# A change to a kernel

A Trainium2 kernel in raw Bass. Each change is traced through the code before it is run; then its result is given, and at the end why.

## The inputs

From the reference program:

~~~python
kernel_name = 'mk_prb_d2_jaxref_r4_67f8dc'
~~~

The reference program's inputs, by name, type and shape:

~~~text
L0_attn_x: float32 [4, 1024, 512]
L0_attn_l_q1: float32 [8]
L0_attn_l_k1: float32 [8]
L0_attn_l_q2: float32 [8]
L0_attn_l_k2: float32 [8]
L0_attn_wq: float32 [1024, 512]
L0_attn_wk: float32 [1024, 512]
L0_attn_wv: float32 [512, 512]
L0_attn_wo: float32 [512, 512]
L0_ffn_W1: float32 [2048, 512]
L0_ffn_W2: float32 [512, 2048]
L0_ffn_W3: float32 [2048, 512]
L1_attn_Wr: float32 [512, 512]
L1_attn_Wf: float32 [512, 512]
L1_attn_Wc: float32 [512, 512]
L1_attn_Wo: float32 [512, 512]
L1_attn_ln_scale: float32 [512]
L1_ffn_router_w: float32 [64, 512]
L1_ffn_w_gate: float32 [64, 512, 192]
L1_ffn_w_up: float32 [64, 512, 192]
L1_ffn_w_down: float32 [64, 192, 512]
~~~

## The kernel

This version passes the check below. Parts that the changes do not touch are left out, as marked.

~~~python
import concourse.bass as bass
from concourse import mybir
from collections import deque
from contextlib import ExitStack
import math
import numpy as np
F32 = mybir.dt.float32
F32R = mybir.dt.float32r
BF16 = mybir.dt.bfloat16
I32 = mybir.dt.int32
ALU = mybir.AluOpType
ACT = mybir.ActivationFunctionType
AX = mybir.AxisListType
P = 128
D = 512
KT = D // P
S = 1024
NT = S // P
# ... lines 19 to 21 left out
E = 64
TOPK = 8
CAP = 128
# ... lines 25 to 29 left out
MASKED = -1e30
ROW = D + E
# ... lines 32 to 35 left out
def hadamard_w2(nc, W2T, had, w2p):
    NC = HID // P
    PIECES = 4
# ... lines 39 to 42 left out
    with ExitStack() as ctx:
        def sb(name, shape, dt=F32):
            return ctx.enter_context(nc.sbuf_tensor(name, shape, dt))
        def sem(name):
            return ctx.enter_context(nc.semaphore(name))
# ... lines 48 to 55 left out
        s_in, s_c, s_h = [sem(f"had_in{i}") for i in range(PIECES)], sem("had_const"), sem("had_hr")
        s_sum, s_dif, s_dif2 = sem("had_sum"), sem("had_dif"), sem("had_dif_pool")
# ... lines 58 to 164 left out
def layer0(nc, x, wqk, wvT, woT, lam, w1T, w3T, w2p, ident_d, mask_d, v_d, split_d, rec_w, ln_scale, gates_d, mv_d, x2, batches):
    STEPS = HEADS * NT
# ... lines 167 to 169 left out
    with ExitStack() as ctx:
        def sb(name, shape, dt=F32):
            return ctx.enter_context(nc.sbuf_tensor(name, shape, dt))
        def pb(name, shape):
            return ctx.enter_context(nc.psum_tensor(name, shape, F32))
        def sem(name):
            return nc.alloc_semaphore(name)
# ... lines 177 to 185 left out
        w1 = sb("w_gate", [P, 2, 2, KT, P], F32R)
        w3 = sb("w_up", [P, 2, 2, KT, P], F32R)
        w2 = sb("w_down", [P, 4, 2, D], F32R)
# ... lines 189 to 197 left out
        Y = sb("layer_sum", [P, NT, D])
        OT = sb("outT", [P, 2 * P])
        ident = sb("ident_sb", [P, P])
        fold = sb("fold", [P, DH])
        identb = sb("identb", [P, P], BF16)
        mask = sb("maskb", [P, P], BF16)
# ... lines 204 to 210 left out
        sums = sb("exp_sums", [P, 16, 2])
# ... lines 212 to 220 left out
        s_c, s_cast, s_half_set, s_prime, s_fold = (sem("z_" + n) for n in ("const", "cast", "half", "prime", "fold"))
# ... lines 222 to 233 left out
        s_scf, s_max, s_exp = sem("z_sc_filled"), sem("z_max"), sem("z_exp")
# ... lines 235 to 366 left out
        def both(v):
# ... lines 368 to 402 left out
        with nc.Block() as block:
            @block.sync
            def _(sp):
# ... lines 406 to 418 left out
                def load_halves(v):
                    kind, b, a, c = v
                    first = piece[kind, 0, a, c]
                    sem_, count = halves_stored(v)
# ... lines 423 to 511 left out
            def _(dve):
# ... lines 513 to 544 left out
                        ins = dve.scalar_tensor_tensor(Q[:, r, 1, c], gbank("P", b, h, q), 0.125,
                                                       Q[:, r, 0, c].bitcast(F32), ALU.mult, ALU.subtract)
                    else:
                        ins = dve.tensor_tensor(K[:, r, 1, c], gbank("P", b, h, q), K[:, r, 0, c].bitcast(F32), ALU.subtract)
                    ins.then_inc(s_gbfree, 1)
                for b, i, hb, s in phases():
# ... lines 551 to 556 left out
                    if b is not None:
# ... lines 558 to 562 left out
                        if g is not None:
                            h = g // 4
                            dve.wait_ge(s_ox, b * GROUPS + g + 1)
                            if h % 2 == 0:
                                at = (b, 16 * (h // 2) + g % 4 * 2 + 1, 2) if h else (b - 1, STEPS + g % 4 * 2 + 1, 2)
# ... lines 568 to 581 left out
                                dve.scalar_tensor_tensor(hf[:, u % 2, :], sg[:, :], 1.0, gbank("GU", b, i), ALU.add, ALU.mult)\
# ... lines 583 to 586 left out
                                dve.tensor_tensor(hf[:, u % 2, :], hf[:, u % 2, :], gbank("GU", b, i), ALU.mult)\
# ... lines 588 to 710 left out
            def _(act):
# ... lines 712 to 745 left out
                for b, i, hb, s in phases():
# ... lines 747 to 770 left out
                    if b is not None:
# ... lines 772 to 780 left out
                        if pair_at(i):
                            at = (b, i - 1) if i % 16 else (b, i - 9) if i > 16 else (b - 1, STEPS + 7)
# ... lines 783 to 819 left out
            def _(pe):
# ... lines 821 to 840 left out
                def gate_up(b, i):
                    u = i // 2
                    m, half = unit(u)
# ... lines 844 to 893 left out
                def scores(b, i):
# ... lines 895 to 898 left out
                    done = b * STEPS + i - (1 if 1 <= j < 4 else 0)
# ... lines 900 to 913 left out
                for b, i, hb, s in phases():
# ... lines 915 to 964 left out
                            project(b, *proj_at(i))
# ... lines 966 to 976 stand in the diff
    FP = FE // FJ
# ... lines 978 to 980 left out
    with ExitStack() as ctx:
        def sb(name, shape, dt=F32):
            return ctx.enter_context(nc.sbuf_tensor(name, shape, dt))
        def pb(name, shape):
            return ctx.enter_context(nc.psum_tensor(name, shape, F32))
        def sem(name):
            return nc.alloc_semaphore("y_" + name)
        PP = pb("proj_ps", [P, 2, D])
        TT = pb("rows_ps", [P, 2, D])
        XP = pb("xt_ps", [P, D])
# ... lines 991 to 997 stand in the diff
        W_fc = sb("w_fc", [P, 2, 2, 2, KT, P], F32R)
        W_r = sb("w_r", [P, 2, 2, KT, P], F32R)
        xT = [sb("t_xT_hi", [P, KT, S], F32R), sb("t_xT_lo", [P, KT, S], F32R)]
        F = sb("forget", [P, 2, GC, S])
        C = sb("cell", [P, 2, GC, S])
        FU = sb("forget_up", [P, GC, S])
        diff = sb("scan_diff", [P, GC, S // 2])
        R = sb("read_gate", [P, KT, S])
        Z = sb("gated", [P, 2, 2, KT, P], F32R)
# ... lines 1007 to 1013 stand in the diff
        mv = sb("t_mv", [P, batches, NT, 2])
# ... lines 1015 to 1034 stand in the diff
        wgu = sb("e_gate_up", [P, 2, 2, KT * FE])
        wd = sb("e_down", [FP, 2, FJ * D])
        xg = sb("e_rows", [P, XG, ROW])
        eT = sb("e_xT", [P, 2, D])
        sg = sb("e_silu", [P, 2, FE])
        hm = sb("e_hidden", [P, 2, FE])
# ... lines 1041 to 1047 stand in the diff
        s_tst = [[sem(f"xn_stored{p}_{t}") for t in range(NT)] for p in range(2)]
        s_mv_in, s_var, s_root, s_shift, s_xn = (sem(n) for n in ("mv_in", "var", "root", "shift", "xn"))
        s_again = [sem(f"xn_again{t}") for t in range(4)]
# ... lines 1051 to 1059 stand in the diff
        s_sq, s_sqs, s_ms, s_mean, s_msq, s_rroot = (sem(n) for n in ("square", "sq_sum", "ms", "mean", "msq", "rms"))
        s_z, s_zh, s_zl = sem("gated"), sem("gated_high"), sem("gated_low")
# ... lines 1062 to 1066 left out
        def route_ops():
            for b in range(batches):
                for i in range(NT + 1):
# ... lines 1070 to 1087 stand in the diff
        def stream():
            yield ("router",), 0
# ... lines 1090 to 1096 left out
            for o in range(batches + 1):
# ... lines 1098 to 1105 left out
                if o < batches:
                    for w in range(2):
                        for c in range(2):
                            for h in range(2):
# ... lines 1110 to 1117 stand in the diff
                    yield ("sums", o - 1, 1), 0.9
                    yield ("rms", o - 1), 0
                    yield ("zsplit", o - 1, 0), 0
                    yield ("zsplit", o - 1, 1), 0
# ... lines 1122 to 1127 left out
                if o < batches:
# ... lines 1129 to 1140 left out
                    if o == batches - 1:
                        yield ("gap",), 20.0
                        yield ("due", o, 1), 0
        def schedule():
            todo, route = deque(stream()), deque(route_ops())
# ... lines 1146 to 1153 stand in the diff
            while todo or n < E:
                s = len(made)
                e = n if started is not None and s >= started and n < E else None
                items, scan_now, route_now = [], [], []
                if e is not None:
                    n += 1
                left = sum(c for _, c in todo)
                allowed = left / max(1, E - 3 - (n - 1)) if e is not None else 0.0
                dve = 0.9 if e is not None else 0.0
                spent = 0.0
# ... lines 1164 to 1170 stand in the diff
                        forced = v[1:] not in done
                        assert (v[1], v[2]) in done or (v[1], v[2]) in gates_at, v
                        while scans and (v[1], v[2]) not in done:
                            x = scans.popleft()
# ... lines 1175 to 1199 left out
                if gates and (gates[0][0] + gates[0][1] == 0 or previous(gates[0]) in done):
                    gates_at[gates[0]] = s
                    items.append(("gates",) + gates.popleft())
                busy = busy + allowed - spent if e is not None else 0.0
                items += [v for at, v in later if at <= s]
                later = [(at, v) for at, v in later if at > s]
                room = min(room, 1.0) + (min(spent + 6.2 - dve, 5.0) if e is not None else (spent if spent else 3.0) - dve)
                while room > 0:
                    took = False
                    if route:
                        v, cost = route[0]
# ... lines 1211 to 1243 stand in the diff
                        room -= scan_cost(x[2])
                        took = True
                        if x[2] == SCAN_OPS - 1:
                            done[x[0], x[1]] = s
# ... lines 1248 to 1250 left out
                for og in [og for og in done if og in asked and og not in zmul_wait]:
                    zmul_wait[og] = True
# ... lines 1253 to 1258 left out
        for e, items, _, _ in plan:
# ... lines 1260 to 1286 left out
        def level(g, k, odd):
            h = 1 << k
            at = (2 * h if odd else h) - 1
# ... lines 1290 to 1296 left out
        with nc.Block() as block:
            @block.sync
            def _(sp):
# ... lines 1300 to 1305 left out
                def load_fc(o, c):
# ... lines 1307 to 1310 left out
                    sp.dma_start(W_fc[:, c % 2].rearrange("p a b k n -> p (a b k n)").bitcast(F32),
                                 gates_d[c][:, 0:4 * D]).then_inc(s_wfc[c % 2], 16)
                def load_r(o, c):
# ... lines 1314 to 1317 left out
                    sp.dma_start(W_r[:, c % 2].rearrange("p b k n -> p (b k n)").bitcast(F32),
                                 gates_d[c][:, 4 * D:6 * D]).then_inc(s_wr[c % 2], 16)
                def load_again(o, t):
# ... lines 1321 to 1323 left out
                    sp.dma_start(xn[:, t % 4, :], tile_rows(table, TURNS[o], t)[:, 0:D]).then_inc(s_again[t % 4], 16)
# ... lines 1325 to 1329 left out
                def load_down(n):
                    if n >= 2:
                        sp.wait_ge(s_y, n - 1)
                    sp.dma_start(wd[:, n % 2, :], w_down[n].rearrange("(p j) n -> p (j n)", j=FJ)).then_inc(s_wd[n % 2], 16)
                sp.dma_start(mv[:, :, :, :].rearrange("p b t n -> p b (t n)"), mv_d.rearrange("b p n -> p b n")).then_inc(s_mv_in, 16)
                for t in range(NT):
# ... lines 1336 to 1343 stand in the diff
                sp.dma_start(table[T:T + P, :], zero).then_inc(s_pad, 16)
                sp.dma_start(out[T:T + P, :], zero[:, 0:D]).then_inc(s_pad, 16)
                for e, items, _, _ in plan:
# ... lines 1347 to 1351 left out
                    for v in items:
                        if v[0] == "head":
                            b, t = v[1:]
                            sp.wait_ge(s_xn, b * NT + t + 1)
                            sp.dma_start(tile_rows(table, b, t)[:, 0:D], x_tile(b, t)).then_inc(s_tst[b % 2][t], 16)
# ... lines 1357 to 1387 left out
                            load_again(v[1], v[2] + 4)
# ... lines 1389 to 1410 stand in the diff
                                      xT[0][:, :, t * P:(t + 1) * P].bitcast(F32), ALU.subtract).then_inc(s_ttl, 1)
# ... lines 1412 to 1445 left out
                def mean_squares(o):
# ... lines 1447 to 1449 left out
                    dve.tensor_scalar(rms[:, :], MS[:, 0:NT], 1.0 / D, RMS_EPS, ALU.mult, ALU.add).then_inc(s_mean, 1)
# ... lines 1451 to 1455 left out
                def route(v):
                    kind, b = v[0], v[1] if len(v) > 1 else None
                    if kind == "top":
                        i = b * NT + v[2]
                        if v[2] == 0:
                            dve.wait_ge(s_lg, b + 1)
                        if v[2] < NT:
                            dve.max(top[:, i, :], L[:, i, :]).then_inc(s_top, 1)
                        if v[2]:
                            dve.wait_ge(s_top, i)
                            dve.match_replace(rest[:, i - 1, :], top[:, i - 1, :], L[:, i - 1, :], -3.0e38).then_inc(s_rest, 1)
# ... lines 1467 to 1481 stand in the diff
                    if kind == "topsum":
                        dve.wait_ge(s_sum, 2)
                        dve.tensor_reduce(den[:, :], ex[:, :, :], AX.X, ALU.add).then_inc(s_sum, 1)
                    if kind == "den":
                        dve.wait_ge(s_sum, 3)
# ... lines 1487 to 1543 stand in the diff
                        dve.tensor_copy(wt[:, e % 4:e % 4 + 1], xg[:, e % XG, D + e:D + e + 1]).then_inc(s_wt, 1)
                    ahead, cost = 0, 0.0
                    while e is not None and ahead < len(scans) and cost < 1.6:
                        cost += scan_cost(scans[ahead][2])
# ... lines 1548 to 1550 left out
                    if e is not None:
                        dve.wait_ge(s_sg, e + 1)
                        dve.tensor_tensor(hm[:, e % 2, :], sg[:, e % 2, :], GU[:, FE:2 * FE], ALU.mult).then_inc(s_hm, 1)
                    for v in items:
                        if v[0] == "head" and v[1] == batches - 1:
                            low_rows(v, v[2])
                        if v[0] == "keep":
                            b = v[1]
                            dve.wait_ge(s_co, b + 1)
                            dve.tensor_copy(L[:, b * NT:(b + 1) * NT, :], CO[:, :].rearrange("p (t e) -> p t e", e=E)).then_inc(s_lg, 1)
# ... lines 1561 to 1579 left out
            def _(pool):
# ... lines 1581 to 1588 left out
                def gates(o, g):
# ... lines 1590 to 1594 left out
                    for k in range(LV - 1):
# ... lines 1596 to 1599 left out
                        pool.tensor_tensor(FU[:, :, base:base + (S >> (k + 1))], level(g, k, False)[0], level(g, k, True)[0],
                                           ALU.mult).then_inc(s_fl, 1)
# ... lines 1602 to 1607 left out
                def scatter(n):
# ... lines 1609 to 1611 left out
                    pool.indirect_dma_start(out, bass.IndirectOffsetOnAxis(slots[:, n:n + 1], 0), ys[:, n % 3, :], None,
                                            compute_op=ALU.add).then_inc(s_chain, 16)
                for b in range(batches):
                    head_root(b)
                opened = False
# ... lines 1617 to 1623 stand in the diff
                            for t in range(NT):
# ... lines 1625 to 1632 left out
                    for v in items:
                        if v[0] == "router":
                            pool.wait_ge(s_wh, 1)
                            pool.tensor_tensor(rw[:, 1].rearrange("p k n -> p (k n)"), xn[:, 0, :],
# ... lines 1637 to 1643 stand in the diff
                                .then_inc(s_gate, 1)
                        if v[0] == "gates":
                            gates(*v[1:])
                        if v[0] == "square":
                            o, g = v[1:]
                            pool.wait_ge(s_sq, 2 * o + g + 1)
                            pool.tensor_tensor(F[:, g, 0, :], F[:, g, 0, :], F[:, g, 1, :], ALU.add).then_inc(s_sqs, 1)
# ... lines 1651 to 1659 left out
                        if v[0] == "yadd":
# ... lines 1661 to 1664 left out
                            pool.dma_start(tile_rows(out, TURNS[o], 4 * q, 4).rearrange("(t p) n -> p t n", p=P), Y[:, q],
                                           accum_op=ALU.add).then_inc(s_chain, 16)
# ... lines 1667 to 1670 left out
            def _(act):
# ... lines 1672 to 1684 left out
                def item(v):
                    if v[0] == "router":
                        act.wait_ge(s_w, 16)
                        act.activation(rw[:, 0].rearrange("p k n -> p (k n)"), xn[:, 0, :], ACT.Copy).then_inc(s_wh, 1)
# ... lines 1689 to 1696 left out
                    if v[0] == "logit":
# ... lines 1698 to 1701 left out
                        act.activation(Y[0:E, h, 0, :], RT[0:E, :], ACT.Copy).then_inc(s_rows, 1)
# ... lines 1703 to 1708 stand in the diff
                    if v[0] == "turn":
                        high_rows(v, v[2])
                    if v[0] == "proj":
                        _, o, w, c, h = v
                        act.wait_ge(s_ppf, pp[v] + 1)
                        half = slice(h * D, (h + 1) * D)
# ... lines 1715 to 1735 left out
                    if v[0] == "zsplit":
# ... lines 1737 to 1740 left out
                        act.activation(Z[:, t % 2, 0], gated_tile(t), ACT.Copy).then_inc(s_zh, 1)
                    if v[0] == "outp":
                        o, t = v[1:]
# ... lines 1744 to 1750 stand in the diff
                def rows_out(n):
                    act.wait_ge(s_xp, n + 1)
                    act.activation(eT[:, n % 2, :], XP[:, :], ACT.Copy).then_inc(s_eT, 1)
                def y_out(n):
# ... lines 1755 to 1758 left out
                    act.activation(ys[:, n % 3, :], YP[:, :], ACT.Copy, scale=wt[:, n % 4:n % 4 + 1]).then_inc(s_ys, 1)
                act.wait_ge(s_c, 48)
                for e, items, _, _ in plan:
                    if e == 0:
                        rows_out(0)
                    if e is not None:
                        act.wait_ge(s_gu, e + 1)
                        act.activation(sg[:, e % 2, :], GU[:, 0:FE], ACT.Silu).then_inc(s_sg, 1)
# ... lines 1767 to 1778 left out
                y_out(E - 1)
# ... lines 1780 to 1786 stand in the diff
                        pe.wait_ge(*((s_ttl, low[u] + 1) if u in low else (s_tth, tt[u] + 1)))
                    for k in range(KT):
                        ins = pe.transpose(rows_bank(v)[:, k * P:(k + 1) * P], tile[:, k * P:(k + 1) * P], ident[:, :])
# ... lines 1790 to 1797 left out
                def item(v, turned):
# ... lines 1799 to 1802 left out
                    if v[0] == "logit":
# ... lines 1804 to 1806 left out
                        if 2 * b + h:
                            pe.wait_ge(s_rows, 2 * b + h)
# ... lines 1809 to 1820 left out
                    if v[0] == "cols":
                        b = v[1]
                        pe.wait_ge(s_rows, 2 * b + 2)
                        if b:
                            pe.wait_ge(s_lg, b)
# ... lines 1826 to 1843 stand in the diff
                        turn(v, xn[:, t % 4, :])
                    if v[0] == "proj":
# ... lines 1846 to 1850 left out
                        dst = open_bank(v)
# ... lines 1852 to 1866 left out
                    if v[0] == "outp":
# ... lines 1868 to 1871 left out
                        dst = open_bank(v)
# ... lines 1873 to 1911 left out
                for e, items, _, _ in plan:
# ... lines 1913 to 1925 left out
                    means += sum(v[0] == "rms" for v in items)
                    if e is not None:
                        hidden_turn(e, means)
# ... lines 1929 to 1935 stand in the diff
        return nc.dram_tensor(name, shape, F32, kind="Internal").ap()
# ... lines 1937 to 1939 left out
    gates_d = scratch("gates_split", (KT, P, 8 * D))
    mv_d = scratch("ln2_moments", (batches, P, 2 * NT))
    table = scratch("token_table", (T + P, ROW))
    hadamard_w2(nc, W2T, had, w2p)
    with nc.cleanup_on_exit():
# ... lines 1945 to 1951 stand in the diff
    import concourse.bacc as _bacc
    from concourse.bass_utils import run_bass_kernel_spmd as _run
    a = {k: np.asarray(v) for k, v in inputs.items()}
    f32 = np.float32
    x = a["L0_attn_x"]
    B, _, _ = x.shape
    T = B * S
# ... lines 1959 to 1964 left out
    ident = np.eye(P, dtype=f32)
    query, key = np.arange(P)[:, None], np.arange(2 * P)[None]
    mask = np.concatenate([np.where(key > query + P * t, MASKED, 0.0) for t in range(2)], 1).astype(f32)
# ... lines 1968 to 1975 stand in the diff
        "wvT": by_partition(a["L0_attn_wv"].T),
        "woT": by_partition(a["L0_attn_wo"].T),
        "lam": np.broadcast_to(lam, (P,) + lam.shape),
        "w1T": a["L0_ffn_W1"].T,
# ... lines 1980 to 1985 left out
        "ln_scale": a["L1_attn_ln_scale"].reshape(KT, P).T,
        "rwT": by_partition(np.concatenate([rw, rw], 0).T),
# ... lines 1988 to 1994 stand in the diff
    for name, v in arrays.items():
        v = np.ascontiguousarray(v)
        sent[f"in_{name}_dram"] = v
        args[name] = nc.dram_tensor(f"in_{name}_dram", v.shape, mybir.dt.from_np(v.dtype), kind="ExternalInput").ap()
# ... lines 1999 to 2002 left out
~~~

## The check

Each version is built for the chip and then run in the instruction-level simulator with its race detector on. The run must end, and the outputs must be finite and agree with the reference within bounds. A version can fail by a data race, a semaphore race, a deadlock, NaN or inf, wrong values, a read of memory that it has not written, or a refusal by the build. The simulator fills memory that was never written with NaN and refuses most reads of bytes that still belong to an earlier tile.

## Change 1, to the kernel above

~~~diff
--- before.py
+++ after.py
@@ -966,11 +966,13 @@
                     if hb is not None and s == HEAD_SLOTS - 1:
                         for q in range(4):
                             project(hb, 0, q)
-def tail(nc, rwT, ident_d, rev_d, pcol_d, w_gate, w_up, w_down, gates_d, mv_d, x2, table, out,
+def tail(nc, rwT, ident_d, whole_d, pad_d, w_gate, w_up, w_down, gates_d, mv_d, x2, table, out,
          batches):
     T = batches * S
     NTT = T // P
-    ROUNDS = CAP // 8
+    G = P // NTT
+    NG = E // G
+    BANKS = 3
     LV = int(math.log2(S))
     GC = 2
     FJ = 2
@@ -991,7 +993,9 @@
         GU = pb("gu_ps", [P, D])
         HP = pb("ht_ps", [P, D])
         YP = pb("y_ps", [P, D])
-        RT, CO, MT, VT, MS = YP, XP, GU, XP, HP[:, FJ * P:FJ * P + 2 * NT]
+        RT, CO, MS = YP, XP, HP[:, FJ * P:FJ * P + 2 * NT]
+        found, start = HP[:, 0:2 * E], HP[:, 2 * E:2 * E + NG]
+        free = [GU, YP, XP]
         slots = sb("slots", [P, E], I32)
         ident = sb("t_ident", [P, P])
         W_o = sb("w_o", [P, KT, 2, D], F32R)
@@ -1007,7 +1011,7 @@
         rw = Z[:, 0]
         xn = sb("xn_again", [P, 4, D])
         Y = sb("rec_out", [P, 2, NT // 2, D])
-        rev = Y[:, 0, 3, :]
+        whole_f = Y[:, 0, 3, 0:3 * P + 4]
         zero = diff[:, :, :].rearrange("p a n -> p (a n)")[:, 0:ROW]
         ones = sb("t_ones", [P, 1])
         neg_half = sb("t_neg_half", [P, NT])
@@ -1015,20 +1019,21 @@
         rstd = sb("t_rstd", [P, batches, NT])
         shift = sb("t_shift", [P, batches, NT])
         rms = sb("t_rms", [P, NT])
-        offset = sb("half_offset", [P, 1])
-        pcol = sb("pcol_sb", [P, 1])
+        pad = sb("pad_rows", [P, 1])
         with ExitStack() as first_use:
             def early(name, shape, dt=F32):
                 return first_use.enter_context(nc.sbuf_tensor(name, shape, dt))
             L = early("all_logits", [P, NTT, E])
             rest = early("without_top", [P, NTT, E])
             ex = early("route_exp", [P, NTT, E])
-            sel = early("selected", [P, NTT, E])
+            sel = early("selected", [P, E, NTT], BF16)
+            past = rest[:, 0:NTT // 2, :].rearrange("p i e -> p (i e)").bitcast(BF16).rearrange("p (g n) -> p g n", n=P)
+            inside = early("slot_in_tile", [P, NG, P], BF16)
+            count = early("running_count", [P, NG, P], BF16)
+            near = early("tokens_ahead", [P, 2, G * P], BF16)
+            whole = early("whole_numbers", [P, 3 * P + 4], BF16)
+            minus = early("minus_one", [P, P], BF16)
             top = early("top_values", [P, NTT, TOPK])
-            drawn = early("drawn", [P, CAP])
-            both = early("both_halves", [E, 2, 2 * CAP])
-            first = early("first_tokens", [E, CAP])
-            vt = early("slot_keys", [P, E])
             tmp = early("slot_tmp", [P, E])
             zsum = early("z_sum", [P, NTT])
             den = early("top_sum", [P, NTT])
@@ -1041,7 +1046,8 @@
         hT = sb("e_hiddenT", [FP, 2, FJ * P])
         wt = sb("e_weight", [P, 4])
         ys = sb("e_y", [P, 3, D])
-        key = [rest[:, :, :].rearrange("p i e -> p (i e)"), L[:, :, :].rearrange("p i e -> p (i e)")]
+        upto, below, slot_no = whole[:, 0:P], whole[:, P:2 * P], whole[:, 2 * P:3 * P]
+        tile_one, one_none = whole[:, 3 * P:3 * P + 2], whole[:, 3 * P + 2:3 * P + 4]
         s_c, s_set, s_w, s_wh, s_wl, s_wo = (sem(n) for n in ("const", "set", "router_in", "router_high", "router_low", "w_o_in"))
         s_half, s_zero, s_pad = sem("half_set"), sem("zeros"), sem("pad_stored")
         s_xa = [[sem(f"x_in{p}_{t}") for t in range(NT)] for p in range(2)]
@@ -1051,9 +1057,9 @@
         s_ttf, s_tth, s_ttl = sem("rows_turned"), sem("rows_high"), sem("rows_low")
         s_rt, s_rows, s_co, s_lg = sem("logits"), sem("logit_rows"), sem("logit_cols"), sem("logits_kept")
         s_top, s_rest, s_sel, s_sub = sem("top"), sem("rest"), sem("selected"), sem("shifted")
-        s_mt, s_revp, s_key, s_exp, s_sum, s_gate = (sem(n) for n in ("masks", "rev_made", "key", "exp", "sum", "gate"))
-        s_gst, s_drawn, s_left, s_mv, s_first = (sem(n) for n in ("gate_stored", "drawn", "left", "moved", "first"))
-        s_vt, s_slot = sem("slots_turned"), sem("slot")
+        s_whole, s_exp, s_sum, s_gate, s_gst = (sem(n) for n in ("whole_made", "exp", "sum", "gate", "gate_stored"))
+        s_cum, s_count, s_start, s_win = (sem(n) for n in ("cumulated", "counts_kept", "tile_starts", "slot_windows"))
+        s_find, s_near, s_found, s_slot = (sem(n) for n in ("slots_found", "compared", "counted", "slot"))
         s_wfc, s_wr = [sem("w_fc0"), sem("w_fc1")], [sem("w_r0"), sem("w_r1")]
         s_ppf, s_ppe = sem("pp_filled"), sem("pp_out")
         s_aff, s_fl, s_scan = sem("forget_made"), sem("forget_level"), sem("scan")
@@ -1070,18 +1076,14 @@
                     yield ("top", b, i), 0.5
                 yield ("sel", b), 0.8
                 yield ("sub", b), 0.8
-                yield ("key", b), 0.9
-                for r in range(6 * (b - 1), min(6 * b, ROUNDS)) if b else ():
-                    yield ("early", r), 2.6
             yield ("zsum",), 2.4
-            for r in range(ROUNDS):
-                yield ("draw", r), 3.0 if r + 1 < ROUNDS else 1.5
-                if r == 3:
-                    yield ("topsum",), 2.4
-                    yield ("den",), 0.8
-            for r in range(ROUNDS):
-                yield ("merge", r), 1.0
-            yield ("slot",), 1.5
+            for q in range(4):
+                yield ("window", q), 1.6
+            yield ("topsum",), 2.4
+            yield ("den",), 0.8
+            for g in range(NG):
+                yield ("near", g), 0.7
+            yield ("slot",), 0.6
         def scan_cost(j):
             k = j // 3 if j < 3 * LV else LV - 2 - (j - 3 * LV) // 3
             return 0.25 + (S >> k) / 950.0
@@ -1110,8 +1112,8 @@
                                 if o and (w, c, h) == (1, 0, 0):
                                     yield ("due", o - 1, 1), 0
                                 yield ("proj", o, w, c, h), 2.7
-                        if o == 0 and w == 0:
-                            yield ("cols", batches - 1), 0.9
+                                if (o, w, c, h) == (0, 0, 0, 0):
+                                    yield ("cols", batches - 1), 0.9
                 else:
                     yield ("gap",), 10.0
                 if o:
@@ -1146,8 +1148,8 @@
             scans, done, asked = deque(), {}, {}
             made, n, busy, room = [], 0, 0.0, 0.0
             started = None
-            ready = {"keep": -1, "mask_turn": {}, "route": 0}
-            cols_at, turn_at, zmul_wait, gates, gates_at = {}, {}, {}, deque(), {}
+            ready, find_at = {}, {}
+            cols_at, zmul_wait, gates, gates_at = {}, {}, deque(), {}
             def previous(og):
                 return (og[0], 0) if og[1] else (og[0] - 1, 1)
             later = []
@@ -1164,7 +1166,7 @@
                 items += [v for at, v in later if at <= s]
                 later = [(at, v) for at, v in later if at > s]
                 while todo and (e is None or spent + todo[0][1] / 2 <= allowed + busy):
-                    if todo[0][0][0] == "due" and todo[0][0][1:] not in done and route and scans and scans[0][0:2] not in gates_at:
+                    if todo[0][0][0] == "due" and route:
                         break
                     v, cost = todo.popleft()
                     if v[0] == "due":
@@ -1211,33 +1213,38 @@
                         k = v[0]
                         b = v[1] if len(v) > 1 else None
                         ok = {"top": cols_at.get(b, s) < s,
-                              "key": b in turn_at and turn_at.get(b, s) < s,
                               "zsum": ready.get("exp", s) < s,
-                              "merge": b != 0 or ready.get("moved", s) < s,
+                              "window": ready.get("start", s) < s,
+                              "topsum": ready.get("mask", s) < s,
+                              "near": find_at.get(b, s) < s,
                               "slot": ready.get("slot", s) < s}.get(k, True)
                         if ok:
                             route.popleft()
                             route_now.append(v)
                             room -= cost
                             took = True
-                            if k == "sel":
-                                turn_at[b] = s + 1
-                                later.append((s + 1, ("selturn", b)))
+                            if k == "sel" and b == batches - 1:
+                                later += [(s + 1, ("cum", 0)), (s + 1, ("cum", 1)), (s + 2, ("cum", 2)), (s + 2, ("cum", 3)),
+                                          (s + 3, ("starts",))]
+                                ready["start"] = s + 3
                             if k == "sub" and b == batches - 1:
                                 ready["exp"] = s + 1
                                 later.append((s + 1, ("exp",)))
                             if k == "zsum":
+                                ready["mask"] = s + 1
                                 later.append((s + 1, ("mask",)))
+                            if k == "window" and b == 3:
+                                for g in range(NG):
+                                    find_at[g] = s + 1 + g // 2
+                                    later.append((find_at[g], ("find", g)))
                             if k == "den":
                                 later.append((s + 1, ("gatestore",)))
-                            if k == "draw" and b == ROUNDS - 1:
-                                ready["moved"] = s + 1
-                                later.append((s + 1, ("move",)))
-                            if k == "merge" and b == ROUNDS - 1:
+                            if k == "near":
+                                later.append((s + 1, ("counted", b)))
                                 ready["slot"] = s + 1
-                                later.append((s + 1, ("slotturn",)))
                             if k == "slot":
-                                started = s + 2
+                                started = s + 1
+                                later.append((s + 1, ("weights",)))
                     if scans and scans[0][0:2] in gates_at and not took:
                         x = scans.popleft()
                         scan_now.append(x)
@@ -1336,8 +1343,8 @@
                     load_x(0, t)
                 sp.dma_start(ident[:, :], ident_d).then_inc(s_c, 16)
                 sp.dma_start(xn[:, 0, :], rwT.rearrange("p k n -> p (k n)")).then_inc(s_w, 16)
-                sp.dma_start(pcol[:, :], pcol_d).then_inc(s_c, 16)
-                sp.dma_start(rev, rev_d[:, 0:D]).then_inc(s_c, 16)
+                sp.dma_start(pad[:, :], pad_d).then_inc(s_c, 16)
+                sp.dma_start(whole_f, whole_d).then_inc(s_c, 16)
                 for t in range(NT):
                     load_x(1, t)
                 sp.wait_ge(s_zero, 1)
@@ -1389,22 +1396,19 @@
                         if v[0] == "gatestore":
                             sp.wait_ge(s_gate, 1)
                             sp.dma_start(table[0:T, D:ROW].rearrange("(n p) e -> p n e", p=P), ex[:, :, :]).then_inc(s_gst, 16)
-                        if v[0] == "move":
-                            sp.wait_ge(s_drawn, 2 * ROUNDS)
-                            sp.dma_start(both[:, 0, 0:CAP], drawn[0:E, :]).then_inc(s_mv, 16)
-                            sp.dma_start(both[:, 0, CAP:2 * CAP], drawn[E:2 * E, :]).then_inc(s_mv, 16)
-                        if v[0] == "slotturn":
+                        if v == ("counted", NG - 2):
                             sp.wait_ge(s_gst, 16)
                             sp.wait_ge(s_pad, 32)
-                            sp.wait_ge(s_left, 2 * ROUNDS - 1)
+                            sp.wait_ge(s_found, NG - 2)
                             load_gate_up(0)
+                        if v[0] == "weights":
+                            sp.wait_ge(s_slot, 3)
+                            load_down(0)
                             load_gate_up(1)
-                            load_down(0)
             @block.vector
             def _(dve):
                 dve.memset(ones[:, :], 1.0).then_inc(s_set, 1)
-                dve.memset(offset[0:E, :], 0.0).then_inc(s_set, 1)
-                dve.memset(offset[E:P, :], float(T // 2 - P)).then_inc(s_set, 1)
+                dve.memset(minus[:, :], -1.0).then_inc(s_set, 1)
                 def low_rows(v, t):
                     dve.wait_ge(s_tth, tt[v] + 1)
                     dve.tensor_tensor(xT[1][:, :, t * P:(t + 1) * P], rows_bank(v).rearrange("p (k n) -> p k n", k=KT),
@@ -1467,15 +1471,9 @@
                     t = slice(b * NT, (b + 1) * NT) if b is not None and b < batches else None
                     if kind == "sel":
                         dve.wait_ge(s_rest, (b + 1) * NT)
-                        dve.tensor_tensor(sel[:, t, :], rest[:, t, :], L[:, t, :], ALU.not_equal).then_inc(s_sel, 1)
+                        dve.tensor_tensor(sel[:, :, t].rearrange("p e i -> p i e"), rest[:, t, :], L[:, t, :], ALU.not_equal).then_inc(s_sel, 1)
                     if kind == "sub":
                         dve.tensor_tensor(ex[:, t, :], L[:, t, :], spread(top[:, t, 0]), ALU.subtract).then_inc(s_sub, 1)
-                    if kind == "key":
-                        if b == 0:
-                            dve.wait_ge(s_revp, 4)
-                        dve.wait_ge(s_mt, b + 1)
-                        dve.scalar_tensor_tensor(key[0][:, b * D:(b + 1) * D], rev, float(-b * S), MT[:, :],
-                                                 ALU.add, ALU.mult).then_inc(s_key, 1)
                     if kind == "zsum":
                         dve.wait_ge(s_exp, 1)
                         dve.tensor_reduce(zsum[:, :], ex[:, :, :], AX.X, ALU.add).then_inc(s_sum, 1)
@@ -1487,57 +1485,40 @@
                         dve.scalar_tensor_tensor(den[:, :], zsum[:, :], 1e-20, den[:, :], ALU.mult, ALU.add).then_inc(s_sum, 1)
                         dve.wait_ge(s_sum, 4)
                         dve.reciprocal(den[:, :], den[:, :]).then_inc(s_sum, 1)
-                    if kind == "early":
-                        r = b
-                        w, half = drawn[:, 8 * r:8 * r + 8], slice(0, T // 4)
-                        if r == 0:
-                            dve.wait_ge(s_key, batches // 2)
-                        else:
-                            dve.wait_ge(s_left, r)
-                        dve.max(w, key[r % 2][:, half]).then_inc(s_drawn, 1)
-                        dve.wait_ge(s_drawn, r + 1)
-                        if r + 1 < ROUNDS:
-                            dve.match_replace(key[(r + 1) % 2][:, half], w, key[r % 2][:, half], 0.0).then_inc(s_left, 1)
-                        else:
-                            dve.tensor_copy(key[0][:, T // 4 - CAP:T // 4], drawn[:, :]).then_inc(s_left, 1)
-                    if kind == "draw":
-                        r = b
-                        w, rest_ = drawn[:, 8 * r:8 * r + 8], slice(T // 4 - CAP, T // 2)
-                        if r == 0:
-                            dve.wait_ge(s_key, batches)
-                        dve.wait_ge(s_left, ROUNDS + r)
-                        dve.max(w, key[r % 2][:, rest_]).then_inc(s_drawn, 1)
-                        if r + 1 < ROUNDS:
-                            dve.wait_ge(s_drawn, ROUNDS + r + 1)
-                            dve.match_replace(key[(r + 1) % 2][:, rest_], w, key[r % 2][:, rest_], 0.0).then_inc(s_left, 1)
-                    if kind == "merge":
-                        r = b
-                        w = first[:, 8 * r:8 * r + 8]
-                        if r == 0:
-                            dve.wait_ge(s_mv, 32)
-                        else:
-                            dve.wait_ge(s_left, 2 * ROUNDS - 1 + r)
-                        dve.max(w, both[:, r % 2, :]).then_inc(s_first, 1)
-                        if r + 1 < ROUNDS:
-                            dve.wait_ge(s_first, r + 1)
-                            dve.match_replace(both[:, (r + 1) % 2, :], w, both[:, r % 2, :], 0.0).then_inc(s_left, 1)
+                    if kind == "window":
+                        if b == 0:
+                            dve.wait_ge(s_start, 1)
+                            dve.tensor_tensor(past[:, :, :], slot_no.unsqueeze(1).to_broadcast([P, NG, P]),
+                                              start.unsqueeze(2).to_broadcast([P, NG, P]), ALU.subtract).then_inc(s_win, 1)
+                        if b == 1:
+                            dve.wait_ge(s_win, 1)
+                            dve.tensor_tensor(inside[:, :, :], past[:, :, :], count[:, :, P - 1:P].to_broadcast([P, NG, P]),
+                                              ALU.is_lt).then_inc(s_win, 1)
+                        if b == 2:
+                            dve.wait_ge(s_win, 2)
+                            dve.scalar_tensor_tensor(inside[:, :, :], past[:, :, :], 0.0, inside[:, :, :], ALU.is_ge, ALU.mult)\
+                               .then_inc(s_win, 1)
+                        if b == 3:
+                            dve.wait_ge(s_win, 3)
+                            dve.tensor_tensor(past[:, :, :], past[:, :, :], inside[:, :, :], ALU.mult).then_inc(s_win, 1)
+                    if kind == "near":
+                        dve.wait_ge(s_find, b + 1)
+                        if b >= 2:
+                            dve.wait_ge(s_found, b - 1)
+                        dve.tensor_scalar(near[:, b % 2, :], free[b % BANKS][:, :], 0.0, None, ALU.is_le).then_inc(s_near, 1)
                     if kind == "slot":
-                        dve.wait_ge(s_vt, 1)
-                        dve.tensor_copy(vt[:, :], VT[:, 0:E]).then_inc(s_slot, 1)
+                        dve.wait_ge(s_found, NG)
+                        v = found.rearrange("p (e n) -> p n e", n=2)
+                        dve.tensor_copy(tmp[:, :], v[:, 1, :]).then_inc(s_slot, 1)
                         dve.wait_ge(s_slot, 1)
-                        dve.tensor_scalar(tmp[:, :], vt[:, :], 0.0, pcol[:, 0:1], ALU.is_equal, ALU.mult).then_inc(s_slot, 1)
+                        dve.scalar_tensor_tensor(tmp[:, :], v[:, 0, :], pad[:, 0:1], tmp[:, :], ALU.subtract, ALU.mult).then_inc(s_slot, 1)
                         dve.wait_ge(s_slot, 2)
-                        dve.tensor_tensor(tmp[:, :], tmp[:, :], vt[:, :], ALU.subtract).then_inc(s_slot, 1)
-                        dve.wait_ge(s_slot, 3)
-                        dve.tensor_scalar(slots[:, :], tmp[:, :], float(T), None, ALU.add).then_inc(s_slot, 1)
+                        dve.tensor_scalar(slots[:, :], tmp[:, :], pad[:, 0:1], None, ALU.add).then_inc(s_slot, 1)
                 dve.wait_ge(s_mv_in, 16)
                 dve.tensor_scalar(rstd[:, :, :], mv[:, :, :, 1], LN_EPS, None, ALU.add).then_inc(s_var, 1)
                 dve.tensor_scalar(shift[:, :, :], mv[:, :, :, 0], -1.0, None, ALU.mult).then_inc(s_var, 1)
                 dve.wait_ge(s_c, 48)
-                dve.wait_ge(s_set, 3)
-                for i in range(3, -1, -1):
-                    dve.tensor_scalar(rev[:, i * P:(i + 1) * P], rev[:, 0:P], -2.0 * P * i, offset[:, 0:1],
-                                      ALU.add, ALU.add).then_inc(s_revp, 1)
+                dve.tensor_copy(whole[:, :], whole_f).then_inc(s_whole, 1)
                 for e, items, scans, routes in plan:
                     if e is not None:
                         dve.wait_ge(s_xg[e % XG], 16 * (e // XG + 1))
@@ -1617,7 +1598,7 @@
                 for e, items, _, _ in plan:
                     if e is not None and not opened:
                         opened = True
-                        pool.wait_ge(s_slot, 4)
+                        pool.wait_ge(s_slot, 3)
                         pool.wait_ge(s_gst, 16)
                         pool.wait_ge(s_pad, 32)
                         for p in range(2):
@@ -1637,7 +1618,7 @@
                                                rw[:, 0].rearrange("p k n -> p (k n)").bitcast(F32), ALU.subtract).then_inc(s_wl, 1)
                         if v[0] == "mask":
                             pool.wait_ge(s_sum, 1)
-                            pool.tensor_tensor(ex[:, :, :], ex[:, :, :], sel[:, :, :], ALU.mult).then_inc(s_sum, 1)
+                            pool.tensor_tensor(ex[:, :, :], ex[:, :, :], sel[:, :, :].rearrange("p e i -> p i e"), ALU.mult).then_inc(s_sum, 1)
                         if v[0] == "gatestore":
                             pool.wait_ge(s_sum, 5)
                             pool.tensor_tensor(ex[:, :, :], ex[:, :, :], den[:, :].unsqueeze(2).to_broadcast([P, NTT, E]), ALU.mult)\
@@ -1703,6 +1684,11 @@
                         if h == 1 and b + 1 < batches:
                             normalise(b + 1, 0)
                             normalise(b + 1, 1)
+                    if v[0] == "cum":
+                        q = v[1]
+                        act.wait_ge(s_cum, q + 1)
+                        act.activation(count[:, G * q:G * q + G, :].rearrange("p g n -> p (g n)"), free[q % BANKS][:, :], ACT.Copy)\
+                           .then_inc(s_count, 1)
                     if v[0] == "exp":
                         act.wait_ge(s_sub, batches)
                         act.activation(ex[:, :, :], ex[:, :, :], ACT.Exp).then_inc(s_exp, 1)
@@ -1744,7 +1730,7 @@
                         act.wait_ge(s_ppf, pp[v] + 1)
                         act.wait_ge(s_rroot, o + 1)
                         if o == 0 and t == 3:
-                            act.wait_ge(s_key, batches)
+                            act.wait_ge(s_whole, 1)
                         if o and t % 4 == 0:
                             act.wait_ge(s_chain, 16 * (link["yadd", o - 1, t // 4] + 1))
                         act.activation(Y[:, t // 4, t % 4, :], bank(v), ACT.Copy, scale=rms[:, t:t + 1]).then_inc(s_ppe, 1)
@@ -1780,7 +1766,8 @@
             @block.tensor
             def _(pe):
                 pe.wait_ge(s_c, 48)
-                pe.wait_ge(s_set, 3)
+                pe.wait_ge(s_set, 2)
+                pe.wait_ge(s_whole, 1)
                 def turn(v, tile):
                     if tt[v] >= 2:
                         u = by_turn[tt[v] - 2]
@@ -1826,18 +1813,40 @@
                         for t in range(NT):
                             ins = pe.transpose(CO[:, t * E:(t + 1) * E], Y[0:E, t // 4, 0, t % 4 * P:(t % 4 + 1) * P], ident[0:E, 0:E])
                         ins.then_inc(s_co, 1)
-                    if v[0] == "selturn":
-                        b = v[1]
-                        pe.wait_ge(s_sel, b + 1)
-                        if b:
-                            pe.wait_ge(s_key, b)
-                        for i in range(NT // 2):
-                            pair = sel[:, b * NT + 2 * i:b * NT + 2 * i + 2, :].rearrange("p h e -> p (h e)")
-                            ins = pe.transpose(MT[:, i * P:(i + 1) * P], pair, ident[:, :])
-                        ins.then_inc(s_mt, 1)
-                    if v[0] == "slotturn":
-                        pe.wait_ge(s_first, ROUNDS)
-                        pe.transpose(VT[:, 0:E], first[:, :], ident[0:E, 0:E]).then_inc(s_vt, 1)
+                    if v[0] == "cum":
+                        q = v[1]
+                        pe.wait_ge(s_sel, batches)
+                        if q == 0:
+                            pe.wait_ge(s_rows, 2 * batches)
+                            pe.wait_ge(s_lg, batches)
+                        if q >= BANKS:
+                            pe.wait_ge(s_count, q - BANKS + 1)
+                        for j in range(G):
+                            g = G * q + j
+                            ins = pe.matmul(free[q % BANKS][:, j * P:(j + 1) * P], sel[:, G * g:G * g + G, :].rearrange("p e i -> p (e i)"),
+                                            upto, start=True, stop=True)
+                        ins.then_inc(s_cum, 1)
+                    if v[0] == "starts":
+                        pe.wait_ge(s_count, NG // G)
+                        pe.matmul(start, below, count[:, :, P - 1], start=True, stop=True).then_inc(s_start, 1)
+                    if v[0] == "find":
+                        g = v[1]
+                        pe.wait_ge(s_win, 4)
+                        if g >= BANKS:
+                            pe.wait_ge(s_near, g - BANKS + 1)
+                        for j in range(G):
+                            rows, dst = slice(j * NTT, (j + 1) * NTT), free[g % BANKS][:, j * P:(j + 1) * P]
+                            pe.matmul(dst, count[rows, g, :], inside[rows, g, :], start=True, stop=False)
+                            ins = pe.matmul(dst, minus[rows, :], past[rows, g, :], start=False, stop=True)
+                        ins.then_inc(s_find, 1)
+                    if v[0] == "counted":
+                        g = v[1]
+                        pe.wait_ge(s_near, g + 1)
+                        for j in range(G):
+                            e, rows = G * g + j, slice(j * NTT, (j + 1) * NTT)
+                            pe.matmul(found[:, 2 * e:2 * e + 2], near[:, g % 2, j * P:(j + 1) * P], one_none, start=True, stop=False)
+                            ins = pe.matmul(found[:, 2 * e:2 * e + 2], inside[rows, g, :], tile_one[rows, :], start=False, stop=True)
+                        ins.then_inc(s_found, 1)
                     if v[0] == "turn":
                         o, t = v[1:]
                         pe.wait_ge(s_again[t % 4], 16 * ((o - 1) * 2 + t // 4 + 1))
@@ -1929,7 +1938,7 @@
                         turned = e + 1
                 down(E - 1)
 def transformer(nc, x, wqk, wvT, woT, lam, w1T, w3T, W2T, wr, wf, wc, wo, ln_scale, rwT, w_gate, w_up, w_down,
-                ident, mask, had, rev, pcol, out):
+                ident, mask, had, whole, pad, out):
     T = x.shape[0]
     batches = T // S
     def scratch(name, shape):
@@ -1945,7 +1954,7 @@
         layer0(nc, x, wqk, wvT, woT, lam, w1T, w3T, w2p, ident, mask, v_d, split_d, (wf, wc, wr, wo), ln_scale,
                gates_d, mv_d, out, batches)
     with nc.cleanup_on_exit():
-        tail(nc, rwT, ident, rev, pcol, w_gate, w_up, w_down, gates_d, mv_d, out, table, out, batches)
+        tail(nc, rwT, ident, whole, pad, w_gate, w_up, w_down, gates_d, mv_d, out, table, out, batches)
 def by_partition(w):
     return np.ascontiguousarray(w.reshape(-1, P, w.shape[1]).transpose(1, 0, 2))
 def kernel(**inputs):
@@ -1968,8 +1977,12 @@
     had = np.ones((1, 1), f32)
     while had.shape[0] < P:
         had = np.block([[had, had], [had, -had]])
-    rev = np.concatenate([np.tile(T - h * (T // 2) - np.arange(T // 2), (E, 1)) for h in range(2)], 0).astype(f32)
-    pcol = np.arange(P, dtype=f32)[:, None]
+    tiles = T // P
+    n = np.arange(P)
+    whole = np.concatenate([n[:, None] <= n[None],
+                            (n[:, None] // tiles == n[None] // tiles) & (n[:, None] < n[None]),
+                            np.tile(n, (P, 1)), P * (n % tiles)[:, None], np.ones((P, 2)), np.zeros((P, 1))], 1).astype(f32)
+    pad = (T + n).astype(f32)[:, None]
     arrays = {
         "x": x.reshape(T, D),
         "wqk": wqk,
@@ -1988,7 +2001,7 @@
         "w_gate": a["L1_ffn_w_gate"],
         "w_up": a["L1_ffn_w_up"],
         "w_down": a["L1_ffn_w_down"],
-        "ident": ident, "mask": mask, "had": had, "rev": rev, "pcol": pcol,
+        "ident": ident, "mask": mask, "had": had, "whole": whole, "pad": pad,
     }
     nc = _bacc.Bacc("TRN2", target_bir_lowering=False, num_devices=1)
     sent, args = {}, {}
~~~

### Trace

1. Hunks in order.
- tail signature: `whole_d, pad_d` replace `rev_d, pcol_d`; new G, NG, BANKS.
- PSUM names: `found`, `start` in HP beside MS; `free = [GU, YP, XP]`.
- `whole_f` lies in Y[:, 0, 3]; `pad` replaces `pcol` and `offset`.
- Early buffers: `sel` becomes BF16 [P, E, NTT]; `past` aliases half of `rest`; `inside`, `count`, `near`, `whole`, `minus` new; drawn/both/first/vt gone.
- Semaphores: s_whole, s_cum, s_count, s_start, s_win, s_find, s_near, s_found.
- route_ops: windows, nears and slot replace key/early/draw/merge.
- stream: ("cols", batches-1) moves earlier.
- schedule: the "due" break now tests only `route`; new `later` items cum, starts, find, counted, weights.
- sp: the loads of constants are replaced, and those of expert weights are re-timed.
- dve: memset of minus, strided sel, window/near/slot, copy of whole.
- pool: slot threshold 3, permuted sel. act: cum evacuation, s_whole wait. pe: cum, starts, find, counted.
- host: whole, pad arrays.

2. Shapes. The old rounds, min(6 * b, 16) up to the last batch, suggest batches = 4. Then T = 4096, NTT = 32, G = 4, NG = 16. `past` is 16*64 fp32 = 2048 bf16 = 16*128, which fits its alias. `whole` has 3*128 + 1 + 2 + 1 = 388 columns, equal to 3*P+4. `tile_one` is (128*(n%32), 1) and `one_none` is (1, 0). The host order agrees.

3. Is the arithmetic right? cum gives, per (expert, tile), the inclusive count to column n, at most 128 and exact in bf16. `start` sums earlier tiles of the same expert. past = slot - start; wherever it is non-negative it is at most 127 and exact, and large negatives round but stay negative. inside marks the one tile that holds the slot. find gives count[n] - past[slot], and `ALU.is_le` against 0 marks the tokens before it. counted sums them and adds 128*tile. An empty slot gives v1 = 0, hence `pad`, which is T + p. The values hold.

4. Is the cum phase ordered? q = 0 waits for `s_rows` 2*batches and `s_lg` batches, so YP and XP have been evacuated. q = 3 reuses GU and waits for s_count >= 1. `starts` waits for s_count >= 4. DVE window 0 waits for s_start, which follows s_sel = batches, so the reads of `rest` by sel are complete before `past` overwrites it. Windows 1 to 3 wait on s_win 1, 2, 3. These close.

5. Removed blocks: the s_set count falls from 3 to 2 with two memsets remaining (ones, minus), matching `pe.wait_ge(s_set, 2)`. s_c still receives three loads, 48. The Y[:, 0, 3] reuse at outp t == 3 waits for s_whole, incremented by the only read of whole_f. s_slot counts three increments and its consumers wait for 3.

6. Operands: tensor ops of window take at most one PSUM input; slot reads `found` with only one PSUM tensor each; `pad[:, 0:1]` is an SBUF scalar. All new matmuls are bf16 by bf16. The early group grows by 4096+4096+2048+776+256 = 11272 bytes and loses 512+2048+512+256+4096 = 7424. It shares space with expert buffers whose sizes are partly left out, so no total is formed.

7. find/near/counted ring. Let w be the step in which window 3 is placed. `find_at[g] = s + 1 + g // 2` puts find 0 and 1 at w+1, 2 and 3 at w+2, 4 and 5 at w+3, and 14 and 15 at w+8. near(b) needs `find_at.get(b, s) < s`, so near(0) is placed at w+2 at the earliest. `later.append((s + 1, ("counted", b)))` then puts counted(0) at w+3 at the earliest.

8. Waits on the first trips. find 0, 1, 2 fill GU, YP, XP without s_near. find(3) at w+2 waits for s_near >= 1, i.e. near(0), which needs only find(0). find(4) at w+3 waits for s_near >= 2, i.e. near(1), which needs only find(1) because `if b >= 2` is false.

9. find(5), also at w+3: `pe.wait_ge(s_near, g - BANKS + 1)` is s_near >= 3, so near(2) must have run. near(2) on DVE executes `dve.wait_ge(s_found, b - 1)`, s_found >= 1. The only increment of s_found is the last matmul of a counted item, so counted(0) must have run. Does counted(0) precede find(5) on the tensor queue?

10. Both are in `later`. All sixteen finds are appended in step w; counted(0) is appended in w+2 or after. `items += [v for at, v in later if at <= s]` keeps append order, and the filter that rebuilds `later` keeps it too. At w+3 the items are find(4), find(5), counted(0) at best; if near(0) is delayed, counted(0) falls in a still later step. The tensor engine's waits sit in its instruction stream, so counted(0) is not issued while find(5) waits.

11. The cycle: find(5) waits for near(2); near(2) waits for counted(0); counted(0) stands behind find(5). Could another increment break it? s_near comes only from near, in order 0, 1, 2; s_found only from counted. Two near halves are the cause: near(2) reuses half 0, which counted(0) reads. The tensor engine's loop over items is partly left out; no printed line reorders items within a step, and the diff does not alter that loop.

12. Does room on DVE rescue it? Placing nears later only moves counted(0) later. No schedule lets near(0) be placed at w+1, since w+1 < w+1 is false. The middle and last trips (find(8), find(15)) are never reached.

13. Remaining: find writes four row groups j*32 of K = 32 into one bank at disjoint columns without a wait. The Trainium skill's PSUM page says different row tiles may not access one bank at the same time, and that software must keep them apart. That is a hazard on silicon, possible as a flagged bank conflict from find(0) on; whether the race detector models writes of one engine this way is not shown.

14. MS shares HP with `found`. The new `due` break holds the next due until route is empty. The lines that order rms against the slot read are left out; it lies after the ring in any case.

15. Weighing: the cycle in step 11 follows from printed placement and thresholds on every schedule that keeps item order. The row-tile conflict would come earlier but only if detected. The forecast is a hang at find(5), with tensor and vector engines waiting on each other.

Verdict before the run: it deadlocks (chance of passing: 6 in 100).

### Result

The version failed with a data race.

~~~text
PsumBankConflict: PSUM bank conflict (core 0): PE WRITE(gu_ps) and the earlier PE WRITE(gu_ps) both use PSUM bank 5, partitions 0-31, and nothing orders them: the earlier instruction is PE instruction #13135 and engine PE is only synchronized with PE instructions through #13109. PSUM collision: two Tensor Engine matmuls from different row tiles (stationary operands at SBUF partitions 0 and 32, tiling mode 32x128) write the same PSUM bank quadrant (partitions 0-127 and 0-127) without ordering. The PE array runs different row tiles of one tiling mode concurrently; on trn2 this is NRT error 1004 (PSUM_COLLISION) at 4 or more fp32 columns per matmul and silently wrong sums at 1-2 columns.
Prior Instruction I-35619 :  PE Matmult out=[dt.float32@gu_ps_set:[[512, 128], [1, 128]]] in=[dt.bfloat16@without_top_set:[[4096, 32], [1, 128]], dt.bfloat16@minus_one_set:[[128, 32], [1, 128]]] start_tensor_calc=False stop_tensor_calc=True tile_size=(32, 128) tile_position=(0, 0) 
Current Instruction I-35620 :  PE Matmult out=[dt.float32@gu_ps_set+128:[[512, 128], [1, 128]]] in=[dt.bfloat16@slot_in_tile_set+65536:[[2048, 32], [1, 128]], dt.bfloat16@running_count_set+65536:[[2048, 32], [1, 128]]] start_tensor_calc=True stop_tensor_calc=False tile_size=(32, 128) tile_position=(32, 0) 
~~~

## Trying a fix

Step 13 found it: I-35619 is find(0)'s `minus` matmul at row 0, I-35620 its `count` matmul at row 32, both in gu_ps bank 5, unordered. `counted` also mixes row tiles. The ring of step 11 stands behind this and needs a new placement.

~~~diff
--- before.py
+++ after.py
@@ -1012,5 +1012,5 @@
         xn = sb("xn_again", [P, 4, D])
         Y = sb("rec_out", [P, 2, NT // 2, D])
-        whole_f = Y[:, 0, 3, 0:3 * P + 4]
+        whole_f = Y[:, 0, 3, 0:3 * P + 2 * G + 2]
         zero = diff[:, :, :].rearrange("p a n -> p (a n)")[:, 0:ROW]
         ones = sb("t_ones", [P, 1])
@@ -1032,5 +1032,5 @@
             count = early("running_count", [P, NG, P], BF16)
             near = early("tokens_ahead", [P, 2, G * P], BF16)
-            whole = early("whole_numbers", [P, 3 * P + 4], BF16)
+            whole = early("whole_numbers", [P, 3 * P + 2 * G + 2], BF16)
             minus = early("minus_one", [P, P], BF16)
             top = early("top_values", [P, NTT, TOPK])
@@ -1048,5 +1048,5 @@
         ys = sb("e_y", [P, 3, D])
         upto, below, slot_no = whole[:, 0:P], whole[:, P:2 * P], whole[:, 2 * P:3 * P]
-        tile_one, one_none = whole[:, 3 * P:3 * P + 2], whole[:, 3 * P + 2:3 * P + 4]
+        tile_one, one_none = whole[:, 3 * P:3 * P + 2 * G], whole[:, 3 * P + 2 * G:3 * P + 2 * G + 2]
         s_c, s_set, s_w, s_wh, s_wl, s_wo = (sem(n) for n in ("const", "set", "router_in", "router_high", "router_low", "w_o_in"))
         s_half, s_zero, s_pad = sem("half_set"), sem("zeros"), sem("pad_stored")
@@ -1149,5 +1149,5 @@
             made, n, busy, room = [], 0, 0.0, 0.0
             started = None
-            ready, find_at = {}, {}
+            ready, find_at, counted_at = {}, {}, {}
             cols_at, zmul_wait, gates, gates_at = {}, {}, deque(), {}
             def previous(og):
@@ -1217,5 +1217,5 @@
                               "window": ready.get("start", s) < s,
                               "topsum": ready.get("mask", s) < s,
-                              "near": find_at.get(b, s) < s,
+                              "near": find_at.get(b, s) < s and counted_at.get(b - 2, -1) < s,
                               "slot": ready.get("slot", s) < s}.get(k, True)
                         if ok:
@@ -1235,11 +1235,15 @@
                                 later.append((s + 1, ("mask",)))
                             if k == "window" and b == 3:
-                                for g in range(NG):
-                                    find_at[g] = s + 1 + g // 2
+                                for g in range(BANKS):
+                                    find_at[g] = s + 1
                                     later.append((find_at[g], ("find", g)))
                             if k == "den":
                                 later.append((s + 1, ("gatestore",)))
                             if k == "near":
+                                counted_at[b] = s + 1
                                 later.append((s + 1, ("counted", b)))
+                                if b + BANKS < NG:
+                                    find_at[b + BANKS] = s + 1
+                                    later.append((s + 1, ("find", b + BANKS)))
                                 ready["slot"] = s + 1
                             if k == "slot":
@@ -1503,5 +1507,5 @@
                             dve.tensor_tensor(past[:, :, :], past[:, :, :], inside[:, :, :], ALU.mult).then_inc(s_win, 1)
                     if kind == "near":
-                        dve.wait_ge(s_find, b + 1)
+                        dve.wait_ge(s_find, G * (b + 1))
                         if b >= 2:
                             dve.wait_ge(s_found, b - 1)
@@ -1837,14 +1841,15 @@
                         for j in range(G):
                             rows, dst = slice(j * NTT, (j + 1) * NTT), free[g % BANKS][:, j * P:(j + 1) * P]
+                            if j:
+                                pe.wait_ge(s_find, G * g + j)
                             pe.matmul(dst, count[rows, g, :], inside[rows, g, :], start=True, stop=False)
-                            ins = pe.matmul(dst, minus[rows, :], past[rows, g, :], start=False, stop=True)
-                        ins.then_inc(s_find, 1)
+                            pe.matmul(dst, minus[rows, :], past[rows, g, :], start=False, stop=True).then_inc(s_find, 1)
                     if v[0] == "counted":
                         g = v[1]
                         pe.wait_ge(s_near, g + 1)
                         for j in range(G):
-                            e, rows = G * g + j, slice(j * NTT, (j + 1) * NTT)
+                            e = G * g + j
                             pe.matmul(found[:, 2 * e:2 * e + 2], near[:, g % 2, j * P:(j + 1) * P], one_none, start=True, stop=False)
-                            ins = pe.matmul(found[:, 2 * e:2 * e + 2], inside[rows, g, :], tile_one[rows, :], start=False, stop=True)
+                            ins = pe.matmul(found[:, 2 * e:2 * e + 2], inside[:, g, :], tile_one[:, 2 * j:2 * j + 2], start=False, stop=True)
                         ins.then_inc(s_found, 1)
                     if v[0] == "turn":
@@ -1982,5 +1987,8 @@
     whole = np.concatenate([n[:, None] <= n[None],
                             (n[:, None] // tiles == n[None] // tiles) & (n[:, None] < n[None]),
-                            np.tile(n, (P, 1)), P * (n % tiles)[:, None], np.ones((P, 2)), np.zeros((P, 1))], 1).astype(f32)
+                            np.tile(n, (P, 1)),
+                            np.repeat(n[:, None] // tiles == np.arange(P // tiles)[None], 2, 1)
+                            * np.tile(np.stack([P * (n % tiles), np.ones(P)], 1), (1, P // tiles)),
+                            np.ones((P, 1)), np.zeros((P, 1))], 1).astype(f32)
     pad = (T + n).astype(f32)[:, None]
     arrays = {
~~~

Each row tile of find waits for the one before it, near waits for four increments per group, and counted uses all 128 rows with masked columns. Finds from 3 on follow the counted item that frees the ring, so step 11's cycle goes. New risks are six more bf16 columns, a longer placement, and later faults in left-out lines such as scheduling assertions or expert buffers reusing early space. Passing is somewhat likelier than not. Chance of passing: 62 in 100.

The patched version passed the check.

The pass confirms that the patched version raises no bank conflict and ends; it was not run on a chip. The self-waits in `find` cure the reported fault: each row tile starts only after the previous one's last matmul has completed. The full-height `tile_one` matmuls in `counted` remove its row tiles; no message shows that those collided. The new placement also holds each near back until `counted` of two groups before has an earlier step. No run tested that placement, or the `counted` hunk, alone.

## Why change 1 failed

The rule that decides is in the message and in the Trainium skill's PSUM page: row tiles of one tiling mode run concurrently, and two of them may not write one bank × quadrant together. Disjoint columns do not help. Before the change these lines had no 32-row matmuls: `selturn` transposed at full height, and `slotturn` was a single transpose.

A chip would be harmed: the matmuls of `find` have 128 columns, where the skill reports the collision error. In the old `counted` a full-height `near` matmul stands between each two row tiles; whether those could overlap is not shown.

The trace in hindsight. Step 13 named the right lines but left them as "whether the race detector models writes of one engine this way is not shown", and step 15 ranked them second, "only if detected". That ranking was the error: the result shows that the check counts a PSUM conflict as a race, and the PSUM page records the collision as measured. `find(0)` precedes `find(5)`, so by the trace's own order the collision is met first. Step 13 also did not mention `counted`.

The ring of steps 7 to 12 recounts correctly from the printed placement, but it also rests on the tensor engine's partly left-out loop keeping the order of the items. That hang was not run, since the conflict came first, and the patched version no longer has this order: each `find` from the fourth on is appended after the `counted` item of three groups before. Its pass therefore neither confirms nor refutes the hang.

To carry over. When matmuls contract over different row slices of the partitions in one tiling mode, check that no two different row tiles write one PSUM bank quadrant without something that orders them, even at disjoint columns. Rank such a conflict by where it is first met.
